# A change to a kernel

A Trainium2 kernel in raw Bass. Each change is traced through the code before it is run; then its result is given, and at the end why.

## The inputs

From the reference program:

~~~python
kernel_name = 'mk_xattn_ffn_d2_seqx_r8_58e187'
~~~

The reference program's inputs, by name, type and shape:

~~~text
x: float32 [32, 64, 256]
ctx_1024: float32 [32, 64, 128]
L0_xattn_Wq: float32 [256, 256]
L0_xattn_bq: float32 [256]
L0_xattn_Wk: float32 [128, 256]
L0_xattn_bk: float32 [256]
L0_xattn_Wv: float32 [128, 256]
L0_xattn_bv: float32 [256]
L0_xattn_Wkv_dca: float32 [128, 512]
L0_xattn_bkv_dca: float32 [512]
L0_xattn_qn_w: float32 [16]
L0_xattn_qn_b: float32 [16]
L0_xattn_kn_w: float32 [16]
L0_xattn_kn_b: float32 [16]
L0_xattn_kn_dca_w: float32 [16]
L0_xattn_kn_dca_b: float32 [16]
L0_xattn_Wo: float32 [256, 256]
L0_xattn_bo: float32 [256]
L0_ffn_gate_w: float32 [256, 768]
L0_ffn_up_w: float32 [256, 768]
L0_ffn_down_w: float32 [768, 256]
L0_ffn_gate_scale: float32 [768]
L0_ffn_up_scale: float32 [768]
L0_ffn_down_scale: float32 [256]
L1_xattn_Wq: float32 [256, 2048]
L1_xattn_Wk: float32 [128, 2048]
L1_xattn_Wv: float32 [128, 2048]
L1_xattn_Wo: float32 [2048, 256]
L1_xattn_gq: float32 [128]
L1_xattn_gk: float32 [128]
L1_ffn_w_gating: float32 [2, 256, 1024]
L1_ffn_w_linear: float32 [1024, 256]
~~~

## The kernel

This version passes the check below. Parts that the changes do not touch are left out, as marked.

~~~python
from contextlib import ExitStack
import numpy as np
import concourse.bass as bass
from concourse import mybir
F32 = mybir.dt.float32
F32R = mybir.dt.float32r
BF16 = mybir.dt.bfloat16
F8 = mybir.dt.float8e4
U32 = mybir.dt.uint32
U16 = mybir.dt.uint16
ALU = mybir.AluOpType
ACT = mybir.ActivationFunctionType
AX = mybir.AxisListType
P = 128
B, S, D, CD = 32, 64, 256, 128
ROWS = B * S
NT = ROWS // P
KD = D // P
PER = P // S
H = 16
# ... lines 21 to 23 left out
MAIN = S - DCA
QK_EPS = 1e-6
SCALE0 = HD0 ** -0.5
PAD = 32
# ... lines 28 to 30 left out
J0 = I0 // P
GT = 4
GR = GT * P
NG = NT // GT
EARLY = {3: (0,), 4: (1,), 5: (2, 3)}
# ... lines 36 to 45 stand in the diff
W1_COLS = KD * H * DH + H * DH
W2_COLS = KD * 2 * I1 + J1 * D
W_CHUNK = 256
W0_CHUNKS = W0_COLS // W_CHUNK
W_PIECE = 1024
W_PIECES = W1_COLS // W_PIECE
NU = NP * NS
# ... lines 53 to 55 left out
def after(eng, sem, count):
    if isinstance(count, int) and count <= 0:
        return
    eng.wait_ge(sem, count)
def run_steps(eng, first, loop_first, loop_last, last, unroll, step):
    for i in range(first, loop_first):
        step(i, i % unroll)
    with eng.Fori(loop_first, loop_last - unroll + 1, unroll) as reg:
        for k in range(unroll):
# ... lines 65 to 81 stand in the diff
    for g in range(first, 1):
        for j in range(steps):
            step(g, j, j % 2)
    with eng.Fori(1, NG - 1, 1) as g:
        for j in range(steps):
# ... lines 87 to 93 left out
def live(i, n):
    return not isinstance(i, int) or 0 <= i < n
def build(nc, A, out):
    x_dram = A["x"].rearrange("b s d -> (b s) d").rearrange("(t p) d -> p t d", p=P)
    out_dram = out.rearrange("b s d -> (b s) d").rearrange("(t p) d -> p t d", p=P)
    ctx_rows = A["ctx_1024"].rearrange("b s d -> (b s) d")
    ctx_dram = ctx_rows.rearrange("(t p) d -> t p d", p=P)
    root = ExitStack()
    with root:
        def sb(stack, name, shape, dt=F32):
            return stack.enter_context(nc.sbuf_tensor(name, shape, dt))
        def sem(name):
            return root.enter_context(nc.semaphore(name))
        bank = [root.enter_context(nc.psum_tensor(f"bank{k}", [P, 512], F32)) for k in range(8)]
        x_sb = sb(root, "x_sb", [P, NT, D])
        ident = sb(root, "ident", [P, P])
        ones_col = sb(root, "ones_col", [P, 1])
        three_half = sb(root, "three_half", [P, 1])
        row_stats = sb(root, "row_stats", [P, NT, 2])
        row_bn = sb(root, "row_bn", [P, NT, 6])
        row_rstd = sb(root, "row_rstd", [P, NT, 1])
        row_u = sb(root, "row_u", [P, NT])
        row_v = sb(root, "row_v", [P, NT])
        rnd = sb(root, "rnd", [P, 2, W_CHUNK])
        gate_sc = sb(root, "gate_sc", [P, J0])
        up_sc = sb(root, "up_sc", [P, J0])
        down_sc = sb(root, "down_sc", [P, D])
        gq_gk = sb(root, "gq_gk", [P, 2])
        w2 = sb(root, "w2", [P, W2_COLS], BF16)
# ... lines 123 to 128 left out
        w1_hi = sb(root, "w1_hi", [P, W1_COLS], F32R)
        w1_lo = sb(root, "w1_lo", [P, W1_COLS], F32R)
        w1_q = [w[:, 0:KD * H * DH].rearrange("p (k n) -> p k n", k=KD) for w in (w1_hi, w1_lo)]
        w1_k = [w[:, KD * H * DH:W1_COLS] for w in (w1_hi, w1_lo)]
# ... lines 133 to 137 left out
        m_lo = sb(root, "m_lo", [P, H, D], F32R)
        c_xhat = sb(root, "c_xhat", [P, 2, D])
# ... lines 140 to 165 left out
        v_blk = sb(sa, "v_blk", [P, 2, PER, H // 2, 2 * HD0])
        prob = sb(sa, "prob", [P, 2, H, S])
# ... lines 168 to 174 left out
        xT_hi = sb(root, "xT_hi", [P, KD, ROWS], F32R)
        xT_lo = sb(root, "xT_lo", [P, KD, ROWS], F32R)
# ... lines 177 to 188 left out
        m_hi = sb(sm, "m_hi", [P, H, D], F32R)
        sv = ExitStack()
        wv_raw = w1_raw[:, 0:H * DH].rearrange("p (h n) -> p h n", h=H)
        wo_raw = w1_raw[:, H * DH:H * (DH + D)].rearrange("p (h n) -> p h n", h=H)
        wvT = sb(sv, "wvT", [P, 4, CD])
# ... lines 194 to 206 stand in the diff
        sums = sb(sc, "sums", [P, 2, 2 * HC])
        half1 = sb(sc, "half1", [P, 2 * HC])
        rstd1 = sb(sc, "rstd1", [P, 2, 2 * HC])
        tmp1 = sb(sc, "tmp1", [P, 2 * HC])
        pr = sb(sc, "pr", [P, 2, HC, S])
# ... lines 212 to 220 stand in the diff
        sm.close()
        sd = ExitStack()
        xT8 = sb(sd, "xT8", [P, KD, ROWS], F8)
        d_xhat = sb(sd, "d_xhat", [P, 2, D])
        gate_b = sb(sd, "gate_b", [P, 2, GR], BF16)
# ... lines 226 to 263 left out
        gate_done, up_done, down_done = sem("gate_done"), sem("up_done"), sem("down_done")
        silu_ready, hid_ready, hid_hi_ready, hid_lo_ready = sem("silu_ready"), sem("hid_ready"), sem("hid_hi_ready"), sem("hid_lo_ready")
        f_scaled, f_updated = sem("f_scaled"), sem("f_updated")
        piece_in = [sem(f"piece_in{n}") for n in range(W_PIECES)]
        w2_magic, w2_added, w2_ready = sem("w2_magic"), sem("w2_added"), sem("w2_ready")
# ... lines 269 to 274 stand in the diff
        k_done, k_sq_ready, k_sum_ready, k_scaled = sem("k_done"), sem("k_sq_ready"), sem("k_sum_ready"), sem("k_scaled")
# ... lines 276 to 283 stand in the diff
        z_done, z_hi_ready, z_lo_ready, out_done, c_updated = [
            sem(n) for n in ("z_done", "z_hi_ready", "z_lo_ready", "out_done", "c_updated")]
        d_xhat_ready, dT_done, dT_ready = sem("d_xhat_ready"), sem("dT_done"), sem("dT_ready")
        d_gate_done, d_up_done, d_down_done = sem("d_gate_done"), sem("d_up_done"), sem("d_down_done")
        gate_b_ready, gelu_ready, up_b_ready, hid_b_ready, hid8_ready = [
# ... lines 289 to 291 left out
        k_bank = (bank[1], bank[7])
        block = root.enter_context(nc.Block())
# ... lines 294 to 296 left out
        BIAS_DMAS = 4 + PER * (4 + 2 + 4)
        RS_N = 6 + GUESS_N + NEWT_N
        def clip_u(n):
            return min(n, NU) if isinstance(n, int) else n
        def clip(n):
            return min(n, NT) if isinstance(n, int) else n
        def newton_steps(eng, done, base, y, half, tmp, first=0, last=NEWT_N):
            for n in range(first, last, 4):
                if n:
                    eng.wait_ge(done, base + n)
                eng.tensor_tensor(tmp, y, y, ALU.mult).then_inc(done, 1)
                eng.wait_ge(done, base + n + 1)
                eng.tensor_tensor(tmp, tmp, half, ALU.mult).then_inc(done, 1)
                eng.wait_ge(done, base + n + 2)
                eng.tensor_tensor(tmp, three_half[:, :].to_broadcast(tmp.shape), tmp, ALU.subtract).then_inc(done, 1)
                eng.wait_ge(done, base + n + 3)
                eng.tensor_tensor(y, y, tmp, ALU.mult).then_inc(done, 1)
        def first_guess(eng, done, base, half, var_sum, scale, eps, y):
            eng.tensor_scalar(half, var_sum, scale * 0.5, eps * 0.5, ALU.mult, ALU.add).then_inc(done, 1)
            eng.tensor_scalar(y, var_sum, scale, eps, ALU.mult, ALU.add).then_inc(done, 1)
            eng.wait_ge(done, base + 2)
            eng.tensor_scalar(y.bitcast(U32), y.bitcast(U32), 1, None, ALU.logical_shift_right).then_inc(done, 1)
            eng.wait_ge(done, base + 3)
            eng.tensor_scalar(y.bitcast(U32), y.bitcast(U32), -1.0, RSQRT_MAGIC, ALU.mult, ALU.add).then_inc(done, 1)
        def weights_in(eng, g, j):
            u, chunks = J0 * g + j, W_PIECE // W_CHUNK
            if isinstance(g, int):
                if u % chunks == 0:
                    eng.wait_ge(piece_in[u // chunks], 2 * 16)
# ... lines 326 to 358 left out
        def _(sp):
# ... lines 360 to 399 left out
            sp.dma_start(up_sc[:, :], A["L0_ffn_up_scale"].rearrange("(j p) -> p j", p=P),
                         allow_slow_non_contiguous=True).then_inc(sc_in, 16)
            sp.dma_start(down_sc[:, :], A["L0_ffn_down_scale"].partition_broadcast(P)).then_inc(sc_in, 16)
            def step(i, k):
                t = i + 1
                if live(t, NT) and live(t - 2, NT):
                    sp.wait_ge(xT_done, t - 1)
                    sp.dma_start(a_ctx[:, (k + 1) % 2, :], ctx_dram[t]).then_inc(ctx_in[(k + 1) % 2], 16)
            run_steps(sp, A_FIRST, A_LOOP0, A_LOOP1, A_LAST, 2, step)
            sp.wait_ge(x_updated, NT)
# ... lines 410 to 412 left out
            for piece in range(W_PIECES):
                cols = slice(piece * W_PIECE, (piece + 1) * W_PIECE)
                half = slice(piece % 2 * W_PIECE, (piece % 2 + 1) * W_PIECE)
                sp.dma_start(w1_raw[:, cols], wide[piece // 2][:, half]).then_inc(piece_in[piece], 16)
                if piece < 2 * KD:
                    sp.dma_start(w2_raw[:, cols], gu[piece]).then_inc(piece_in[piece], 16)
                else:
                    js = slice((piece - 2 * KD) * J1 // 2, (piece - 2 * KD + 1) * J1 // 2)
                    sp.dma_start(w2_raw[:, cols].rearrange("p (j n) -> p j n", n=D), down[:, js, :]).then_inc(piece_in[piece], 16)
            sp.wait_ge(w1_lo_ready, H * DH // W_CHUNK)
            sp.dma_start(wv_raw, A["L1_xattn_Wv"].rearrange("p (h n) -> p h n", h=H)).then_inc(wvo_in, 16)
            for half in range(2):
                hs = slice(half * H // 2, (half + 1) * H // 2)
                sp.wait_ge(w1_lo_ready, (H * DH + (half + 1) * H // 2 * D) // W_CHUNK)
                sp.dma_start(wo_raw[:, hs, :], A["L1_xattn_Wo"].rearrange("(h p) n -> p h n", p=P)[:, hs, :]).then_inc(wvo_in, 16)
            for n, name in enumerate(("gq", "gk")):
                sp.dma_start(gq_gk[:, n:n + 1], A["L1_xattn_" + name].rearrange("(p n) -> p n", n=1)).then_inc(g_in, 16)
            sp.wait_ge(m_lo_ready, H // 2)
# ... lines 431 to 436 stand in the diff
                sp.wait_ge(cT_done, p - 1)
                sp.wait_ge(ctx_split, p - 1)
                load(p, p % 2)
            for g in range(NG):
                rows = slice(GT * g, GT * (g + 1))
                sp.wait_ge(d_updated, GT * (g + 1))
                sp.dma_start(out_dram[:, rows, :], x_sb[:, rows, :]).then_inc(stored, 16)
            sp.wait_ge(stored, NG * 16)
        @block.gpsimd
        def _(pool):
            pool.memset(ident[:, :], 0.0).then_inc(consts, 1)
            pool.memset(ones_col[:, :], 1.0).then_inc(consts, 1)
            pool.memset(three_half[:, :], 1.5).then_inc(consts, 1)
            pool.wait_ge(consts, 3)
            pool.affine_select(out=ident[:, :], in_=ident[:, :], compare_op=ALU.not_equal, fill=1.0,
# ... lines 452 to 458 left out
            def step(i, k):
                par, nxt = k % 2, (k + 1) % 2
                t = i + 1
                if live(t, NT):
                    pool.wait_ge(xhat_ready, t + 1)
                    pool.tensor_tensor(x_sb[:, t, :], x_sb[:, t, :], bo_bc[:, :], ALU.add).then_inc(x_biased, 1)
                t = i
                if live(t, NT):
                    pool.wait_ge(scaled, t + 1)
                    after(pool, t_done, t - 1)
                    for s in range(2):
                        heads = qk_norm[:, s * H:(s + 1) * H, :]
                        pool.tensor_tensor(heads, heads, ln_w[:, s, :].unsqueeze(1).to_broadcast([P, H, HD0]),
                                           ALU.mult).then_inc(affine, 1)
                    for s in range(2):
                        pool.wait_ge(affine, AFF_N * t + 1 + s)
                        pool.tensor_tensor(
                            qk_pad[:, par, s, :, :, 0:HD0].rearrange("p c g d -> p g c d"),
                            qk_norm[:, s * H:(s + 1) * H, :].rearrange("p (g c) d -> p g c d", g=GRP),
                            ln_b[:, s, :].unsqueeze(1).unsqueeze(1).to_broadcast([P, GRP, NCH, HD0]),
                            ALU.add).then_inc(affine, 1)
                c = i
                if live(c, W0_CHUNKS):
                    pool.wait_ge(magic_steps, 2 * c + 2)
                    cols = bass.ds(c * W_CHUNK, W_CHUNK)
                    magic = rnd[:, par, :]
                    pool.tensor_tensor(w0_raw[:, cols], w0_raw[:, cols], magic, ALU.add).then_inc(w0_steps, 1)
                    pool.wait_ge(w0_steps, 2 * c + 1)
                    pool.tensor_tensor(w0[:, cols], w0_raw[:, cols], magic, ALU.subtract).then_inc(w0_steps, 1)
                t = i - 1
                if live(t, NT):
                    pool.wait_ge(inv_ready, t + 1)
                    for seg, (lo, hi) in enumerate(((0, MAIN), (MAIN, S))):
                        pool.tensor_tensor(prob[:, nxt, :, lo:hi], prob[:, nxt, :, lo:hi],
                                           sinv[:, nxt, seg, :].unsqueeze(2).to_broadcast([P, H, hi - lo]), ALU.mult).then_inc(prob_ready, 1)
# ... lines 494 to 498 left out
            def step(g, j, par):
                u = J0 * g + j
                cols = bass.ds(u * W_CHUNK, W_CHUNK)
                pool.wait_ge(w2_magic, 2 * (u + 1))
                pool.tensor_tensor(w2_raw[:, cols], w2_raw[:, cols], rnd[:, par, :], ALU.add).then_inc(w2_added, 1)
                pool.wait_ge(w2_added, u + 1)
                pool.tensor_tensor(w2[:, cols], w2_raw[:, cols], rnd[:, par, :], ALU.subtract).then_inc(w2_ready, 1)
# ... lines 506 to 513 stand in the diff
                if live(u, NU):
                    pool.wait_ge(p_shifted, u + 1)
                    pool.wait_ge(newton1, NEWT_N * i)
                    pool.tensor_tensor(pr[:, par, :, :], pr[:, par, :, :],
                                       rstd1[:, 1 - par, HC:2 * HC].unsqueeze(2).to_broadcast([P, HC, S]), ALU.mult).then_inc(p_scaled, 1)
# ... lines 519 to 528 stand in the diff
            dve.wait_ge(x_first, 16)
            for t in range(GT):
                dve.bn_stats(row_bn[:, t, :], x_sb[:, t, :]).then_inc(row_steps, 1)
            def centre(base, views, sums):
                n = len(views)
                for view, total in zip(views, sums):
                    dve.tensor_reduce(total, view, AX.X, ALU.add).then_inc(centred, 1)
                dve.wait_ge(centred, base + n)
                dve.tensor_scalar(qk_mean[:, :], qk_mean[:, :], 1.0 / HD0, None, ALU.mult).then_inc(centred, 1)
                if n > 1:
                    dve.tensor_scalar(qk_half[:, :], qk_half[:, :], 1.0 / HD0, None, ALU.mult).then_inc(centred, 1)
                dve.wait_ge(centred, base + n + (2 if n > 1 else 1))
                for view, total in zip(views, sums):
                    dve.tensor_tensor(view, view, total.unsqueeze(2).to_broadcast(view.shape), ALU.subtract).then_inc(centred, 1)
# ... lines 543 to 550 left out
            dve.tensor_tensor(wkv_lo[:, :, 0, :].rearrange("p s (h d) -> p s h d", d=HD0), main,
                              wkv_hi[:, :, 0, :].bitcast(F32).rearrange("p s (h d) -> p s h d", d=HD0), ALU.subtract).then_inc(w_lo_ready, 1)
            dve.tensor_tensor(wkv_lo[:, :, 1, :], wraw[:, 2 * D:4 * D].rearrange("p (s n) -> p s n", s=2),
                              wkv_hi[:, :, 1, :].bitcast(F32), ALU.subtract).then_inc(w_lo_ready, 1)
            dve.tensor_tensor(wq_lo[:, :, :], wraw[:, 4 * D:6 * D].rearrange("p (k n) -> p k n", k=KD),
                              wq_hi[:, :, :].bitcast(F32), ALU.subtract).then_inc(w_lo_ready, 1)
            dve.wait_ge(zeros, 4)
            def normalised(t, k):
                after(dve, xT_done, t - 1)
                dve.tensor_scalar(a_xhat[:, k, :], x_sb[:, t, :], row_stats[:, t, 0:1], row_rstd[:, t, :],
                                  ALU.subtract, ALU.mult).then_inc(xhat_ready, 1)
            normalised(0, 0)
            def step(i, k):
                par, nxt = k % 2, (k + 1) % 2
                t = i - 1
                if live(t, NT):
                    dve.wait_ge(max_ready, 4 * (t + 1))
                    after(dve, pt_done, t - 1)
                    for c in range(2):
                        half = bank[5 + c][:, :].rearrange("p (h s) -> p h s", s=S)
                        hh = slice(c * H // 2, (c + 1) * H // 2)
# ... lines 572 to 582 left out
                if live(t, NT):
# ... lines 584 to 587 left out
                    for seg, (lo, hi) in enumerate(((0, MAIN), (MAIN, S))):
                        for cp in range(2):
                            keys = bank[0][:, D:D + P].rearrange("p (b s) -> p b s", b=PER)[:, :, lo:hi]
# ... lines 591 to 624 left out
                if live(t, NT):
                    dve.wait_ge(v_done, t + 1)
                    after(dve, o_done, t - 1)
                    for b in range(PER):
                        for odd in range(2):
                            half = slice(odd * S, (odd + 1) * S)
# ... lines 631 to 651 left out
                if live(t, NT):
                    dve.wait_ge(s_group, GRP * (t + 1))
                    after(dve, shifted, 4 * t)
                    for c in range(2):
                        half = bank[5 + c][:, :].rearrange("p (h s) -> p h s", s=S)
                        hh = slice(c * H // 2, (c + 1) * H // 2)
# ... lines 658 to 667 left out
            def transposed_lo(t, k):
                dve.wait_ge(fT_hi, t + 1)
                cols = bass.ds(t * P, P)
# ... lines 671 to 675 left out
            def xhat_lo(t, k):
                dve.wait_ge(cxT_hi, t + 1)
                cols = bass.ds(t * P, P)
# ... lines 679 to 684 left out
            def step(g, j, par):
# ... lines 686 to 702 left out
                cols = bass.ds(u * W_CHUNK, W_CHUNK)
                weights_in(dve, g, j)
                dve.wait_ge(w1_hi_ready, u + 1)
                dve.tensor_tensor(w1_lo[:, cols], w1_raw[:, cols], w1_hi[:, cols].bitcast(F32), ALU.subtract).then_inc(w1_lo_ready, 1)
# ... lines 707 to 715 left out
            def group_output(g):
                for b in range(2):
# ... lines 718 to 721 left out
                    rows = x_sb[:, bass.ds(GT * g + 2 * b, 2), :]
                    dve.tensor_tensor(y_tmp[:, :, :], two, down_sc[:, :].unsqueeze(1).to_broadcast([P, 2, D]), ALU.mult).then_inc(f_scaled, 1)
                    dve.wait_ge(f_scaled, 2 * g + b + 1)
                    dve.tensor_tensor(rows, y_tmp[:, :, :], rows, ALU.add).then_inc(f_updated, 2)
# ... lines 726 to 731 left out
            for n in range(H // 2):
                dve.wait_ge(m_hi_ready, n + 1)
                dve.tensor_tensor(m_lo[:, 2 * n:2 * n + 2, :].rearrange("p h n -> p (h n)"), bank[1 + n % 2][:, :],
                                  m_hi[:, 2 * n:2 * n + 2, :].bitcast(F32).rearrange("p h n -> p (h n)"), ALU.subtract).then_inc(m_lo_ready, 1)
            dve.wait_ge(m_lo_ready, H // 2)
            dve.memset(sums[:, :, :], 1.0).then_inc(sums_set, 1)
            dve.wait_ge(sums_set, 1)
            dve.wait_ge(g_in, 2 * 16)
            dve.tensor_tensor(gk_q[:, :], gq_gk[:, 0:1], gq_gk[:, 1:2], ALU.mult).then_inc(g_ready, 1)
            for t in range(NT - GT, NT + 1):
                if t < NT:
                    xhat(t, t % 2, c_xhat)
                if t > NT - GT:
# ... lines 745 to 754 stand in the diff
                if live(u, NU):
                    dve.wait_ge(newton1, NEWT_N * (u + 1))
                    after(dve, kT_done, u - 1)
                    dve.tensor_tensor(k_sc[:, 1 - par, :, :], k_bank[1 - par][:, :].rearrange("p (h n) -> p h n", n=DH),
                                      rstd1[:, 1 - par, 0:HC].unsqueeze(2).to_broadcast([P, HC, DH]), ALU.mult).then_inc(k_scaled, 1)
                if live(i, NU):
                    dve.wait_ge(k_sq_ready, i + 1)
                    dve.tensor_reduce(sums[:, par, 0:HC], k_sq[:, :, :], AX.X, ALU.add).then_inc(k_sum_ready, 1)
                if live(i, NU + 1):
                    dve.wait_ge(k_sum_ready, clip_u(i + 1))
                    after(dve, q_sum_ready, i)
                    after(dve, p_scaled, i - 2)
# ... lines 767 to 776 stand in the diff
                    dve.tensor_tensor(z_lo[:, :, :].rearrange("p h n -> p (h n)"), bank[5][:, :],
# ... lines 778 to 807 stand in the diff
                dve.wait_ge(out_done, NS * (p + 1))
                tiles = bass.ds(2 * p, 2)
                dve.tensor_tensor(x_sb[:, tiles, :], bank[6][:, :].rearrange("p (a n) -> p a n", a=2), x_sb[:, tiles, :], ALU.add).then_inc(c_updated, 1)
# ... lines 811 to 817 stand in the diff
                after(dve, dT_done, t - 1)
                dve.tensor_scalar(d_xhat[:, k, :], x_sb[:, t, :], row_stats[:, t, 0:1], row_rstd[:, t, :],
                                  ALU.subtract, ALU.mult).then_inc(d_xhat_ready, 1)
            for t in range(GT):
# ... lines 822 to 831 left out
            def hidden8(u, par):
                dve.wait_ge(gelu_ready, u + 1)
                dve.tensor_tensor(hid_b[:, par, :], gelu_b[:, par, :], up_b[:, par, :], ALU.mult).then_inc(hid_b_ready, 1)
# ... lines 835 to 838 left out
                dve.tensor_scalar(h_magic_b[:, :], h_pow[:, :], E4M3_LEAST, E4M3_IN_BF16, ALU.max, ALU.mult).then_inc(h_steps, 1)
                dve.wait_ge(h_steps, 3 * u + 2)
                dve.tensor_tensor(h_sum[:, :], hid_b[:, par, :], h_magic_b[:, :], ALU.add).then_inc(h_steps, 1)
                dve.wait_ge(h_steps, 3 * u + 3)
                after(dve, d_down_done, u - 1)
                dve.tensor_tensor(hid8[:, par, :], h_sum[:, :], h_magic_b[:, :], ALU.subtract).then_inc(hid8_ready, 1)
            def group_output8(g):
                for b in range(2):
# ... lines 847 to 850 left out
                    rows = x_sb[:, bass.ds(GT * g + 2 * b, 2), :]
                    dve.tensor_copy(y_b[:, :, :], two).then_inc(d_rounded_y, 1)
                    dve.wait_ge(d_rounded_y, 2 * g + b + 1)
                    dve.tensor_tensor(rows, y_b[:, :, :], rows, ALU.add).then_inc(d_updated, 2)
# ... lines 855 to 858 left out
        def _(act):
# ... lines 860 to 865 left out
            def step(i, k):
                par, nxt = k % 2, (k + 1) % 2
                t = i + 1
                if live(t, NT):
# ... lines 870 to 872 left out
                    keys = bank[0][:, D:D + P].rearrange("p (b s) -> p b s", b=PER)
# ... lines 874 to 901 left out
                if live(t, NT):
                    act.wait_ge(pt_done, t + 1)
                    after(act, o_done, t)
                    for s in range(2):
                        act.activation(probT[:, 4 * s:4 * s + 4, :].rearrange("p c n -> p (c n)"), bank[3 + s][:, :], ACT.Copy).then_inc(pt_evac, 1)
            run_steps(act, A_FIRST, A_LOOP0, A_LOOP1, A_LAST, 2, step)
            def transposed_hi(t, k):
                act.wait_ge(fT_done, t + 1)
                act.activation(xT_hi[:, :, bass.ds(t * P, P)], bank[6 + k][:, 0:D].rearrange("p (k n) -> p k n", k=KD), ACT.Copy).then_inc(fT_hi, 1)
            def xhat_hi(t, k):
                act.wait_ge(cxT_done, t + 1)
                act.activation(xT_hi[:, :, bass.ds(t * P, P)], bank[6 + k][:, 0:D].rearrange("p (k n) -> p k n", k=KD), ACT.Copy).then_inc(cxT_hi, 1)
            for t in range(GT):
                transposed_hi(t, t % 2)
            def hidden_hi(u, par):
                act.wait_ge(hid_ready, u + 1)
                after(act, down_done, u - 1)
                act.activation(hid_hi[:, par, :], hid[:, par, :], ACT.Copy).then_inc(hid_hi_ready, 1)
            def step(g, j, par):
# ... lines 921 to 932 left out
                cols = bass.ds(u * W_CHUNK, W_CHUNK)
                act.activation(w1_hi[:, cols], w1_raw[:, cols], ACT.Copy).then_inc(w1_hi_ready, 1)
            run_groups(act, J0, 0, step)
            hidden_hi(NG * J0 - 1, 1)
            for n in range(H // 2):
                if n % 2 == 0:
                    act.wait_ge(wvT_done, n // 2 + 1)
                    after(act, m_done, n)
                    act.activation(wvT[:, :, :].rearrange("p h n -> p (h n)"), bank[0][:, :], ACT.Copy).then_inc(wvT_ready, 1)
                act.wait_ge(m_done, n + 1)
                act.activation(m_hi[:, 2 * n:2 * n + 2, :].rearrange("p h n -> p (h n)"), bank[1 + n % 2][:, :], ACT.Copy).then_inc(m_hi_ready, 1)
            for t in range(NT - GT, NT):
# ... lines 945 to 951 stand in the diff
                par = s % 2
                if live(i, NU):
# ... lines 954 to 959 stand in the diff
                    after(act, s_done, u - 1)
                    act.activation(kT[:, 1 - par, :, :].rearrange("p h n -> p (h n)"), bank[2][:, :], ACT.Copy, scale=gk_q[:, :]).then_inc(kT_ready, 1)
                u = i - 2
# ... lines 963 to 990 stand in the diff
            for t in range(GT):
                transposed_evac(t, t % 2)
            def step(g, j, par):
                u = J1 * g + j
                act.wait_ge(d_gate_done, u + 1)
                after(act, gelu_ready, u - 1)
                act.activation(gate_b[:, par, :], bank[par][:, :], ACT.Copy).then_inc(gate_b_ready, 1)
                act.wait_ge(d_up_done, u + 1)
                after(act, hid_b_ready, u - 1)
                act.activation(up_b[:, par, :], bank[2 + par][:, :], ACT.Copy).then_inc(up_b_ready, 1)
# ... lines 1001 to 1010 left out
        def three(out_, w, v, start, stop, last_of=None):
            (wh, wl), (vh, vl) = w, v
            nc.tensor.matmul(out_, wh, vh, start=start, stop=False)
            nc.tensor.matmul(out_, wh, vl, start=False, stop=False)
            return nc.tensor.matmul(out_, wl, vh, start=False, stop=stop)
        def each_once(cT):
            return cT.rearrange("p b c s -> p (b c s)")[:, S:3 * S]
        @block.tensor
        def _(pe):
# ... lines 1020 to 1022 left out
            def step(i, k):
# ... lines 1024 to 1087 left out
                if live(t, NT):
                    pe.wait_ge(t_evac, 2 * (t + 1))
                    after(pe, shifted, 4 * t)
                    for g in (0, 2, 1, 3):
                        rows = slice(g * PAD, (g + 1) * PAD)
# ... lines 1093 to 1136 left out
            def step(g, j, par):
                u = J0 * g + j
                rows = bass.ds(g * GR, GR)
# ... lines 1140 to 1162 left out
            for n in range(H // 2):
                if n % 2 == 0:
                    after(pe, wvT_ready, n // 2)
                    for hh in range(4):
                        last = nc.tensor.transpose(bank[0][:, hh * P:(hh + 1) * P], wv_raw[:, 2 * n + hh, :], ident[:, :])
                    last.then_inc(wvT_done, 1)
                    pe.wait_ge(wvT_ready, n // 2 + 1)
                after(pe, m_lo_ready, n - 1)
# ... lines 1171 to 1174 left out
            pe.wait_ge(m_lo_ready, H // 2)
            for t in range(NT - GT, NT):
                after(pe, cxT_lo, t - 1)
                xhat_T(t, t % 2, t % 2, c_xhat)
            pe.wait_ge(cxT_lo, NT)
# ... lines 1180 to 1199 stand in the diff
                    pe.wait_ge(pT_lo_ready, u + 1)
# ... lines 1201 to 1271 stand in the diff
                after(pe, dT_ready, t - 1)
                for kk in range(KD):
                    last = nc.tensor.transpose(bank[6 + k][:, kk * P:(kk + 1) * P], d_xhat[:, k, kk * P:(kk + 1) * P], ident[:, :])
                last.then_inc(dT_done, 1)
            for t in range(GT):
                transposed8(t, t % 2)
            def down8(g, j, par):
# ... lines 1279 to 1282 left out
                for r in range(GT):
                    last = nc.tensor.matmul(bank[4 + r // 2][:, (r % 2) * D:(r % 2 + 1) * D],
                                            hid8[:, par, r * P:(r + 1) * P], w2_down[:, j, :],
                                            start=j == 0 and r % 2 == 0, stop=j == J1 - 1, skip_group_check=True)
                last.then_inc(d_down_done, 1)
            def step(g, j, par):
                u = J1 * g + j
                rows = bass.ds(g * GR, GR)
                if j == 0:
                    pe.wait_ge(dT_ready, GT * (g + 1))
                for s, (done, free) in enumerate(((d_gate_done, gate_b_ready), (d_up_done, up_b_ready))):
                    after(pe, free, u - 1)
                    for kk in range(KD):
                        last = nc.tensor.matmul(bank[2 * s + par][:, :], w2_gu[:, kk, s, j * P:(j + 1) * P], xT8[:, kk, rows],
                                                start=kk == 0, stop=kk == KD - 1)
# ... lines 1298 to 1325 left out
~~~

## The check

Each version is built for the chip and then run in the instruction-level simulator with its race detector on. The run must end, and the outputs must be finite and agree with the reference within bounds. A version can fail by a data race, a semaphore race, a deadlock, NaN or inf, wrong values, a read of memory that it has not written, or a refusal by the build. The simulator fills memory that was never written with NaN and refuses most reads of bytes that still belong to an earlier tile.

## Change 1, to the kernel above

~~~diff
--- before.py
+++ after.py
@@ -36,10 +36,10 @@
 DH = 128
 RMS_EPS = 1e-5
 SCALE1 = DH ** -0.5
-HS = 2
-HC = 2 * HS
+HC = 4
+TS = H // HC
 NP = NT // 2
-NS = H // HS
+NS = 2 * TS
 I1 = 1024
 J1 = I1 // P
 W0_COLS = KD * 2 * I0 + J0 * D
@@ -65,17 +65,14 @@
             step(reg + k, (loop_first + k) % unroll)
     for i in range(loop_last, last):
         step(i, i % unroll)
-def run_units(eng, step, pair):
+def run_units(step, pair):
     def one_pair(p, pp):
         for s in range(NS):
             if s == 1:
                 pair(p, pp)
             step(p, NS * p + s, s, pp)
-    one_pair(0, 0)
-    with eng.Fori(1, NP - 2, 2) as p:
-        for n in range(2):
-            one_pair(p + n, 1 - n)
-    one_pair(NP - 1, 1)
+    for p in range(NP):
+        one_pair(p, p % 2)
     for s in range(4):
         step(NP, NU + s, s, 0)
 def run_groups(eng, steps, first, step):
@@ -194,13 +191,15 @@
         sv.close()
         sc = ExitStack()
         c_ctx = sb(sc, "c_ctx", [P, 2, 2, CD])
-        c_ctx_hi = sb(sc, "c_ctx_hi", [P, 2, 2, CD], F32R)
-        c_ctx_lo = sb(sc, "c_ctx_lo", [P, 2, 2, CD], F32R)
+        k_ctx = sb(sc, "k_ctx", [P, 2, 2, PER, CD])
+        c_ctx_hi = sb(sc, "c_ctx_hi", [P, 2, 2, PER, CD], F32R)
+        c_ctx_lo = sb(sc, "c_ctx_lo", [P, 2, 2, PER, CD], F32R)
         c_cT_hi = sb(sc, "c_cT_hi", [P, 2, 2, P], F32R)
         c_cT_lo = sb(sc, "c_cT_lo", [P, 2, 2, P], F32R)
         gk_q = sb(sc, "gk_q", [P, 1])
         qT = sb(sc, "qT", [P, 2, HC, P])
-        q_sq = sb(sc, "q_sq", [P, 2, HC, P])
+        q_rows = sb(sc, "q_rows", [P, HC, DH])
+        q_sq = sb(sc, "q_sq", [P, HC, DH])
         k_sq = sb(sc, "k_sq", [P, HC, DH])
         k_sc = sb(sc, "k_sc", [P, 2, HC, DH])
         kT = sb(sc, "kT", [P, 2, HC, P])
@@ -212,9 +211,9 @@
         pmax = sb(sc, "pmax", [P, HC])
         psums = sb(sc, "psums", [P, HC])
         pinv = sb(sc, "pinv", [P, 2, HC])
-        p_blk = sb(sc, "p_blk", [P, 2, HC, P])
-        pT_hi = sb(sc, "pT_hi", [P, HC, P], F32R)
-        pT_lo = sb(sc, "pT_lo", [P, HC, P], F32R)
+        p_n = sb(sc, "p_n", [P, 2, HC, S])
+        pT_hi = sb(sc, "pT_hi", [P, HC // 2, P], F32R)
+        pT_lo = sb(sc, "pT_lo", [P, HC // 2, P], F32R)
         z_hi = sb(sc, "z_hi", [P, HC, P], F32R)
         z_lo = sb(sc, "z_lo", [P, HC, P], F32R)
         sc.close()
@@ -269,6 +268,7 @@
         wvo_in, g_in = sem("wvo_in"), sem("g_in")
         wvT_done, wvT_ready, m_done, m_hi_ready, m_lo_ready = sem("wvT_done"), sem("wvT_ready"), sem("m_done"), sem("m_hi_ready"), sem("m_lo_ready")
         c_ctx_in = [sem("c_ctx_in0"), sem("c_ctx_in1")]
+        k_ctx_in = [sem("k_ctx_in0"), sem("k_ctx_in1")]
         g_ready, sums_set = sem("g_ready"), sem("sums_set")
         c_xhat_ready, cxT_done, cxT_hi, cxT_lo = sem("c_xhat_ready"), sem("cxT_done"), sem("cxT_hi"), sem("cxT_lo")
         cT_done, cT_hi, cT_lo, ctx_split = sem("cT_done"), sem("cT_hi"), sem("cT_lo"), sem("ctx_split")
@@ -276,8 +276,9 @@
         q_done, qT_ready, q_sq_ready, q_sum_ready = sem("q_done"), sem("qT_ready"), sem("q_sq_ready"), sem("q_sum_ready")
         guess1, newton1 = sem("guess1"), sem("newton1")
         s_done = sem("s_done")
-        ctx_hi_ready, blk_zero = sem("ctx_hi_ready"), sem("blk_zero")
-        kT_done, kT_ready, sq_done = sem("kT_done"), sem("kT_ready"), sem("sq_done")
+        ctx_hi_ready = sem("ctx_hi_ready")
+        kT_done, kT_ready = sem("kT_done"), sem("kT_ready")
+        q_copied, qT_done = sem("q_copied"), sem("qT_done")
         pmax_ready, p_shifted, p_scaled, p_exp, psum_ready, pinv_ready, p_ready = [
             sem(n) for n in ("pmax_ready", "p_shifted", "p_scaled", "p_exp", "psum_ready", "pinv_ready", "p_ready")]
         pT_done, pT_hi_ready, pT_lo_ready = sem("pT_done"), sem("pT_hi_ready"), sem("pT_lo_ready")
@@ -431,6 +432,9 @@
             def load(p, pp):
                 rows = ctx_rows[p * 2 * P:(p + 1) * 2 * P, :].rearrange("(a r) d -> r a d", a=2)
                 sp.dma_start(c_ctx[:, pp, :, :], rows).then_inc(c_ctx_in[pp], 16)
+                keys = ctx_rows[p * 2 * P:(p + 1) * 2 * P, :].rearrange("(a b r) d -> r a b d", a=2, b=PER)
+                for half in range(2):
+                    sp.dma_start(k_ctx[half * S:(half + 1) * S, pp, :, :, :], keys).then_inc(k_ctx_in[pp], 16)
             load(0, 0)
             load(1, 1)
             for p in range(2, NP):
@@ -506,8 +510,6 @@
                 pool.wait_ge(hid_hi_ready, u + 1)
                 pool.tensor_tensor(hid_lo[:, par, :], hid[:, par, :], hid_hi[:, par, :].bitcast(F32), ALU.subtract).then_inc(hid_lo_ready, 1)
             run_groups(pool, J0, 0, step)
-            pool.wait_ge(m_lo_ready, H // 2)
-            pool.memset(p_blk[:], 0.0).then_inc(blk_zero, 1)
             def step(p, i, s, pp):
                 par = s % 2
                 u = i - 2
@@ -519,10 +521,16 @@
                 if live(i, NU + 1):
                     pool.wait_ge(guess1, GUESS_N * (i + 1))
                     newton_steps(pool, newton1, NEWT_N * i, rstd1[:, par, :], half1[:, :], tmp1[:, :])
+                u = i - 2
+                if live(u, NU):
+                    pool.wait_ge(pinv_ready, u + 1)
+                    after(pool, pT_done, u - 1)
+                    pool.tensor_tensor(p_n[:, par, :, :], pr[:, par, :, :],
+                                       pinv[:, par, :].unsqueeze(2).to_broadcast([P, HC, S]), ALU.mult).then_inc(p_ready, 1)
             def pair(p, pp):
                 pool.wait_ge(ctx_hi_ready, p + 1)
-                pool.tensor_tensor(c_ctx_lo[:, pp, :, :], c_ctx[:, pp, :, :], c_ctx_hi[:, pp, :, :].bitcast(F32), ALU.subtract).then_inc(ctx_split, 1)
-            run_units(pool, step, pair)
+                pool.tensor_tensor(c_ctx_lo[:, pp, :, :, :], k_ctx[:, pp, :, :, :], c_ctx_hi[:, pp, :, :, :].bitcast(F32), ALU.subtract).then_inc(ctx_split, 1)
+            run_units(step, pair)
         @block.vector
         def _(dve):
             dve.wait_ge(consts, 4)
@@ -745,10 +753,9 @@
                     xhat_lo(t - 1, (t - 1) % 2)
             def ctx_lo(p, pp):
                 dve.wait_ge(cT_hi, p + 1)
-                dve.tensor_tensor(c_cT_lo[:, pp, :, :], bank[2][:, 0:2 * P].rearrange("p (a n) -> p a n", a=2),
+                dve.tensor_tensor(c_cT_lo[:, pp, :, :], bank[1][:, 0:2 * P].rearrange("p (a n) -> p a n", a=2),
                                   c_cT_hi[:, pp, :, :].bitcast(F32), ALU.subtract).then_inc(cT_lo, 1)
             ctx_lo(0, 0)
-            dve.wait_ge(blk_zero, 1)
             def step(p, i, s, pp):
                 par = s % 2
                 u = i - 1
@@ -767,10 +774,6 @@
                     first_guess(dve, guess1, GUESS_N * i, half1[:, :], sums[:, par, :], 1.0 / DH, RMS_EPS, rstd1[:, par, :])
                 if s == 4 and live(i - 5, NU):
                     output(p - 1)
-                u = i - 2
-                if live(u, NU):
-                    dve.wait_ge(p_exp, u + 1)
-                    dve.tensor_reduce(psums[:, :], pr[:, par, :, :], AX.X, ALU.add).then_inc(psum_ready, 1)
                 u = i - 4
                 if live(u, NU):
                     dve.wait_ge(z_hi_ready, u + 1)
@@ -778,30 +781,27 @@
                                       z_hi[:, :, :].bitcast(F32).rearrange("p h n -> p (h n)"), ALU.subtract).then_inc(z_lo_ready, 1)
                 u = i - 2
                 if live(u, NU):
+                    dve.wait_ge(p_exp, u + 1)
+                    dve.tensor_reduce(psums[:, :], pr[:, par, :, :], AX.X, ALU.add).then_inc(psum_ready, 1)
                     dve.wait_ge(psum_ready, u + 1)
+                    after(dve, p_ready, 1 * (u - 1))
                     dve.reciprocal(pinv[:, par, :], psums[:, :]).then_inc(pinv_ready, 1)
-                    dve.wait_ge(pinv_ready, u + 1)
-                    after(dve, pT_done, u - 1)
-                    for b in range(PER):
-                        q = slice(b * S, (b + 1) * S)
-                        dve.tensor_tensor(p_blk[q, par, :, q], pr[q, par, :, :],
-                                          pinv[q, par, :].unsqueeze(2).to_broadcast([S, HC, S]), ALU.mult).then_inc(p_ready, 1)
-                u = i - 3
-                if live(u, NU):
-                    dve.wait_ge(pT_hi_ready, u + 1)
-                    dve.tensor_tensor(pT_lo[:, :, :], bank[4][:, :].rearrange("p (c n) -> p c n", n=P),
-                                      pT_hi[:, :, :].bitcast(F32), ALU.subtract).then_inc(pT_lo_ready, 1)
-                if live(i, NU):
-                    dve.wait_ge(sq_done, i + 1)
-                    dve.tensor_copy(sums[:, 1 - par, HC:2 * HC], bank[3][:, HC * S:HC * S + HC]).then_inc(q_sum_ready, 1)
                 u = i - 1
                 s4 = bank[3][:, 0:HC * S].rearrange("p (h s) -> p h s", s=S)
                 if live(u, NU):
                     dve.wait_ge(s_done, u + 1)
                     dve.tensor_reduce(pmax[:, :], s4, AX.X, ALU.max).then_inc(pmax_ready, 1)
                     dve.wait_ge(pmax_ready, u + 1)
-                    after(dve, p_ready, 2 * (u - 1))
+                    after(dve, p_ready, 1 * (u - 1))
                     dve.tensor_tensor(pr[:, 1 - par, :, :], s4, pmax[:, :].unsqueeze(2).to_broadcast([P, HC, S]), ALU.subtract).then_inc(p_shifted, 1)
+                if live(i, NU):
+                    dve.wait_ge(q_sq_ready, i + 1)
+                    dve.tensor_reduce(sums[:, 1 - par, HC:2 * HC], q_sq[:, :, :], AX.X, ALU.add).then_inc(q_sum_ready, 1)
+                u = i - 3
+                if live(u, NU):
+                    dve.wait_ge(pT_hi_ready, u + 1)
+                    dve.tensor_tensor(pT_lo[:, :, :], bank[4][:, 0:HC // 2 * P].rearrange("p (c n) -> p c n", n=P),
+                                      pT_hi[:, :, :].bitcast(F32), ALU.subtract).then_inc(pT_lo_ready, 1)
                 if s == 5 and live(i + 3, NU):
                     ctx_lo(p + 1, 1 - pp)
             def output(p):
@@ -811,7 +811,7 @@
                 dve.wait_ge(c_updated, p + 1)
                 for a in range(2):
                     dve.bn_stats(row_bn[:, 2 * p + a, :], x_sb[:, 2 * p + a, :]).then_inc(row_steps, 1)
-            run_units(dve, step, lambda p, pp: None)
+            run_units(step, lambda p, pp: None)
             row_rstd_of(dve, 8, 3, 0, NT - GT)
             output(NP - 1)
             def transposed8(t, k):
@@ -945,7 +945,7 @@
                 xhat_hi(t, t % 2)
             def ctx_hi(p, pp):
                 act.wait_ge(cT_done, p + 1)
-                act.activation(c_cT_hi[:, pp, :, :].rearrange("p a n -> p (a n)"), bank[2][:, 0:2 * P], ACT.Copy).then_inc(cT_hi, 1)
+                act.activation(c_cT_hi[:, pp, :, :].rearrange("p a n -> p (a n)"), bank[1][:, 0:2 * P], ACT.Copy).then_inc(cT_hi, 1)
             ctx_hi(0, 0)
             act.wait_ge(g_ready, 1)
             def step(p, i, s, pp):
@@ -954,6 +954,11 @@
                     act.wait_ge(k_done, i + 1)
                     after(act, k_sum_ready, i)
                     act.activation(k_sq[:, :, :].rearrange("p h n -> p (h n)"), k_bank[par][:, :], ACT.Square).then_inc(k_sq_ready, 1)
+                u = i - 4
+                if live(u, NU):
+                    act.wait_ge(z_done, u + 1)
+                    after(act, out_done, u)
+                    act.activation(z_hi[:, :, :].rearrange("p h n -> p (h n)"), bank[5][:, :], ACT.Copy).then_inc(z_hi_ready, 1)
                 u = i - 1
                 if live(u, NU):
                     act.wait_ge(kT_done, u + 1)
@@ -963,28 +968,27 @@
                 if live(u, NU):
                     act.wait_ge(p_scaled, u + 1)
                     act.activation(pr[:, par, :, :], pr[:, par, :, :], ACT.Exp, scale=SCALE1).then_inc(p_exp, 1)
-                u = i - 4
-                if live(u, NU):
-                    act.wait_ge(z_done, u + 1)
-                    after(act, out_done, u)
-                    act.activation(z_hi[:, :, :].rearrange("p h n -> p (h n)"), bank[5][:, :], ACT.Copy).then_inc(z_hi_ready, 1)
                 if live(i, NU):
                     act.wait_ge(q_done, i + 1)
-                    after(act, sq_done, i - 1)
-                    act.activation(q_sq[:, par, :, :].rearrange("p h n -> p (h n)"), bank[0][:, :], ACT.Square).then_inc(q_sq_ready, 1)
-                    after(act, s_done, i - 1)
-                    act.activation(qT[:, par, :, :].rearrange("p h n -> p (h n)"), bank[0][:, :], ACT.Copy).then_inc(qT_ready, 1)
+                    after(act, qT_done, i)
+                    act.activation(q_rows[:, :, :].rearrange("p h n -> p (h n)"), bank[0][:, :], ACT.Copy).then_inc(q_copied, 1)
+                    after(act, q_sum_ready, i)
+                    act.activation(q_sq[:, :, :].rearrange("p h n -> p (h n)"), bank[0][:, :], ACT.Square).then_inc(q_sq_ready, 1)
                 if s == 5 and live(i + 3, NU):
                     ctx_hi(p + 1, 1 - pp)
                 u = i - 3
                 if live(u, NU):
                     act.wait_ge(pT_done, u + 1)
                     after(act, z_done, u)
-                    act.activation(pT_hi[:, :, :].rearrange("p c n -> p (c n)"), bank[4][:, :], ACT.Copy).then_inc(pT_hi_ready, 1)
+                    act.activation(pT_hi[:, :, :].rearrange("p c n -> p (c n)"), bank[4][:, 0:HC // 2 * P], ACT.Copy).then_inc(pT_hi_ready, 1)
+                if live(i, NU):
+                    act.wait_ge(qT_done, i + 1)
+                    after(act, s_done, i - 1)
+                    act.activation(qT[:, par, :, :].rearrange("p h n -> p (h n)"), bank[2][:, :], ACT.Copy).then_inc(qT_ready, 1)
             def pair(p, pp):
-                act.wait_ge(c_ctx_in[pp], 8 * (p - pp) + 16)
-                act.activation(c_ctx_hi[:, pp, :, :], c_ctx[:, pp, :, :], ACT.Copy).then_inc(ctx_hi_ready, 1)
-            run_units(act, step, pair)
+                act.wait_ge(k_ctx_in[pp], 16 * (p - pp) + 32)
+                act.activation(c_ctx_hi[:, pp, :, :, :], k_ctx[:, pp, :, :, :], ACT.Copy).then_inc(ctx_hi_ready, 1)
+            run_units(step, pair)
             def transposed_evac(t, k):
                 act.wait_ge(dT_done, t + 1)
                 act.activation(xT8[:, :, bass.ds(t * P, P)], bank[6 + k][:, 0:D].rearrange("p (k n) -> p k n", k=KD), ACT.Copy, saturate=False).then_inc(dT_ready, 1)
@@ -1180,20 +1184,22 @@
             def ctx_T(p, pp):
                 pe.wait_ge(c_ctx_in[pp], 8 * (p - pp) + 16)
                 for a in range(2):
-                    last = nc.tensor.transpose(bank[2][:, a * P:(a + 1) * P], c_ctx[:, pp, a, :], ident[:, :])
+                    last = nc.tensor.transpose(bank[1][:, a * P:(a + 1) * P], c_ctx[:, pp, a, :], ident[:, :])
                 last.then_inc(cT_done, 1)
             ctx_T(0, 0)
             def step(p, i, s, pp):
                 par = s % 2
+                a, g = divmod(s, TS)
+                za, zg = divmod((s - 4) % NS, TS)
                 if live(i, NU):
                     if s == 0:
                         pe.wait_ge(cT_lo, p + 1)
+                    if s == 6:
+                        pe.wait_ge(cT_lo, min(p + 2, NP))
                     after(pe, k_scaled, i - 1)
-                    cols = slice(s * HS * DH, (s + 1) * HS * DH)
-                    for a in range(2):
-                        last = three(k_bank[par][:, a * HS * DH:(a + 1) * HS * DH], (c_cT_hi[:, pp, a, :], c_cT_lo[:, pp, a, :]),
-                                     (w1_k[0][:, cols], w1_k[1][:, cols]), True, True)
-                    last.then_inc(k_done, 1)
+                    cols = slice(g * HC * DH, (g + 1) * HC * DH)
+                    three(k_bank[par][:, :], (c_cT_hi[:, pp, a, :], c_cT_lo[:, pp, a, :]),
+                          (w1_k[0][:, cols], w1_k[1][:, cols]), True, True).then_inc(k_done, 1)
                 u = i - 4
                 if live(u, NU):
                     zp = 1 - pp if s < 4 else pp
@@ -1201,71 +1207,69 @@
                     if s == 4:
                         pe.wait_ge(ctx_split, p + 1)
                     after(pe, z_lo_ready, u)
-                    for a in range(2):
-                        couples = slice(a * HS, (a + 1) * HS)
-                        last = three(bank[5][:, a * HS * P:(a + 1) * HS * P].rearrange("p (c n) -> p c n", n=P),
-                                     (c_ctx_hi[:, zp, a, :], c_ctx_lo[:, zp, a, :]), (pT_hi[:, couples, :], pT_lo[:, couples, :]), True, True)
+                    for half in range(2):
+                        rows = slice(half * S, (half + 1) * S)
+                        for b in range(PER):
+                            q = slice(b * S, (b + 1) * S)
+                            last = three(bank[5][:, :].rearrange("p (c h n) -> p c h n", h=2, n=P)[:, :, half, q],
+                                         (c_ctx_hi[rows, zp, za, b, :], c_ctx_lo[rows, zp, za, b, :]), (pT_hi[rows, :, q], pT_lo[rows, :, q]), True, True)
                     last.then_inc(z_done, 1)
                 u = i - 1
                 if live(u, NU):
                     pe.wait_ge(k_scaled, u + 1)
-                    after(pe, kT_ready, u)
-                    if s == 6:
-                        pe.wait_ge(cT_lo, min(p + 2, NP) if isinstance(p, int) else p + 2)
+                    pe.wait_ge(qT_ready, u + 1)
                     for n in range(HC):
                         last = nc.tensor.transpose(bank[2][:, n * P:(n + 1) * P], k_sc[:, 1 - par, n, :], ident[:, :])
                     last.then_inc(kT_done, 1)
                 if live(i, NU):
-                    after(pe, qT_ready, i)
-                    rows = bass.ds(p * 2 * P, 2 * P)
-                    for hh in range(HS):
-                        h = HS * s + hh
-                        for kk in range(KD):
-                            last = three(bank[0][:, hh * 2 * P:(hh + 1) * 2 * P], tuple(w[:, kk, h * DH:(h + 1) * DH] for w in w1_q),
-                                         (xT_hi[:, kk, rows], xT_lo[:, kk, rows]), kk == 0, kk == KD - 1)
+                    after(pe, q_sq_ready, i)
+                    rows = bass.ds((2 * p + a) * P, P)
+                    cols = slice(g * HC * DH, (g + 1) * HC * DH)
+                    for kk in range(KD):
+                        last = three(bank[0][:, :], (xT_hi[:, kk, rows], xT_lo[:, kk, rows]),
+                                     (w1_q[0][:, kk, cols], w1_q[1][:, kk, cols]), kk == 0, kk == KD - 1)
                     last.then_inc(q_done, 1)
                 if s == 5 and live(i + 3, NU):
-                    pe.wait_ge(kT_ready, i)
+                    pe.wait_ge(k_scaled, i)
                     ctx_T(p + 1, 1 - pp)
                 u = i - 1
                 if live(u, NU):
                     pe.wait_ge(kT_ready, u + 1)
                     pe.wait_ge(qT_ready, u + 1)
                     after(pe, p_shifted, u)
-                    pe.wait_ge(q_sum_ready, i)
                     for n in range(HC):
                         for b in range(PER):
                             q = slice(b * S, (b + 1) * S)
-                            last = nc.tensor.matmul(bank[3][q, n * S:(n + 1) * S], qT[:, 1 - par, n % HS * 2 + n // HS, q],
+                            last = nc.tensor.matmul(bank[3][q, n * S:(n + 1) * S], qT[:, 1 - par, n, q],
                                                     kT[:, 1 - par, n, q], start=True, stop=True)
                     last.then_inc(s_done, 1)
                 u = i - 3
                 if live(u, NU):
-                    pe.wait_ge(p_ready, 2 * (u + 1))
+                    pe.wait_ge(p_ready, 1 * (u + 1))
                     after(pe, pT_lo_ready, u)
-                    for n in range(HC):
-                        last = nc.tensor.transpose(bank[4][:, n * P:(n + 1) * P], p_blk[:, 1 - par, n, :], ident[:, :])
+                    for c in range(HC // 2):
+                        last = nc.tensor.transpose(bank[4][:, c * P:(c + 1) * P],
+                                                   p_n[:, 1 - par, 2 * c:2 * c + 2, :].rearrange("p h s -> p (h s)"), ident[:, :])
                     last.then_inc(pT_done, 1)
                 if live(i, NU):
-                    pe.wait_ge(q_sq_ready, i + 1)
-                    after(pe, p_shifted, i - 1)
+                    pe.wait_ge(q_copied, i + 1)
+                    after(pe, kT_ready, i)
                     for n in range(HC):
-                        last = nc.tensor.matmul(bank[3][:, HC * S + n:HC * S + n + 1], q_sq[:, par, n % HS * 2 + n // HS, :], ones_col[:, :], start=True, stop=True)
-                    last.then_inc(sq_done, 1)
+                        last = nc.tensor.transpose(bank[2][:, n * P:(n + 1) * P], q_rows[:, n, :], ident[:, :])
+                    last.then_inc(qT_done, 1)
                 u = i - 4
                 if live(u, NU):
-                    z_step = (s - 4) % NS
                     pe.wait_ge(z_lo_ready, u + 1)
-                    if z_step == 0:
+                    if s == 4:
                         after(pe, c_updated, p)
                     for n in range(HC):
-                        h = HS * z_step + n % HS
+                        h = HC * zg + n
                         for m, (z, w) in enumerate(((z_hi, m_hi), (z_hi, m_lo), (z_lo, m_hi))):
-                            last = nc.tensor.matmul(bank[6][:, n // HS * D:(n // HS + 1) * D], z[:, n, :], w[:, h, :],
-                                                    start=z_step == 0 and n == 0 and m == 0,
-                                                    stop=z_step == NS - 1 and n % HS == HS - 1 and m == 2, skip_group_check=True)
+                            last = nc.tensor.matmul(bank[6][:, za * D:(za + 1) * D], z[:, n, :], w[:, h, :],
+                                                    start=s == 4 and n == 0 and m == 0,
+                                                    stop=zg == TS - 1 and n == HC - 1 and m == 2, skip_group_check=True)
                     last.then_inc(out_done, 1)
-            run_units(pe, step, lambda p, pp: None)
+            run_units(step, lambda p, pp: None)
             pe.wait_ge(w2_ready, NG * J0)
             def transposed8(t, k):
                 pe.wait_ge(d_xhat_ready, t + 1)
~~~

### Trace

1. Hunks in order.
- Constants: HC=4, TS=4, NS=8. NP=8 and NU=64 are unchanged in value.
- `run_units` becomes a Python loop over 8 pairs.
- Buffers: `k_ctx` is new, `c_ctx_hi/lo` gain a PER axis, `q_rows` is new, `q_sq` is single, `p_blk` becomes `p_n`, and `pT_hi/lo` are halved.
- Semaphores: `k_ctx_in`, `q_copied` and `qT_done` come; `blk_zero` and `sq_done` go.
- SP: two more loads per pair.
- Pool: the memset goes; the `p_n` multiply comes; `c_ctx_lo` is made from `k_ctx`.
- DVE: `ctx_lo` reads bank 1; the reductions are reordered; the q sums come from `q_sq`.
- ACT: `ctx_hi` reads bank 1; the q copy and square come from bank 0; qT comes from bank 2.
- PE: K, Q, z, the scores, pT, qT and the output product are reindexed.

2. Loop parameters. Pair p uses pp = p%2. The old loop gave p=1 pp 1 and p=2 pp 0, and the tail `step(NP, NU + s, s, 0)` has 8%2=0. The slots agree. `8 * (p - pp) + 16` gives 16, 16, 32, ... as before.

3. `k_ctx` loads. Each load adds 2*16 to `k_ctx_in[pp]`; ACT waits `16 * (p - pp) + 32`, which is 32 at p=0 and 1, 64 at p=2, and 128 at p=7. The full count is taken each time. Can load(2) overwrite data still being read? SP waits ctx_split >= 1, which follows the Pool read of pair 0, and that follows `ctx_hi_ready`, the ACT read. Both halves [0:64] and [64:128] are written, so no byte is unwritten. The source shape [64,2,2,128] matches the destination.

4. Space. HI/LO grow by 2 KiB each and `k_ctx` adds 4 KiB; `p_n` saves 2 KiB, the pT pair saves 2 KiB, and q is even. The net is +4 KiB per partition. The total cannot be formed from the printed lines.

5. Bank 1 for the context transpose. At s=5 (i=8p+5), K(i) uses bank 7. Bank 1 held K(i-1), and `pe.wait_ge(k_scaled, i)` covers its last reader; the square precedes it through the sums. K(i+1) at s=6 writes bank 1 after `cT_lo` >= min(p+2, 8), so after both ACT and DVE reads. At p=7 no ctx_T is issued and the wait is 8, which was reached at p=6. The first ctx_T follows m_lo_ready 8. Closed.

6. Bank 2 has two users. kT(i-1) transposes wait `qT_ready` >= i, so the qT copy of unit i-1 has been read. qT(i) transposes wait `kT_ready` >= i, so kT(i-1) has been read. The two alternate with no gap.

7. Bank 0 and the q buffers. Q(i) waits q_sq_ready i; the copy of i-1 was waited through q_copied before its transposes. `q_rows` is rewritten after qT_done i and `q_sq` after q_sum_ready i. qT[par] waits s_done i-1, which covers score unit i-2, the slot's last reader.

8. Probability buffers. Pool writes p_n[par] for u=i-2 after pT_done u-1, hence unit u-2. DVE rewrites pr[1-par] for u=i-1 after p_ready u-1, hence its previous holder u-2. pinv has the same bound. The increment per unit is now 1, and all three waits use factor 1. `psums` is rewritten only after p_exp of the next unit. That exp follows Pool's scale, which stands behind the multiply that waited pinv_ready.

9. Deadlock, middle step i=20. PE: K(20), z(16), kT(19), Q(20), scores(19), pT(17), qT(20), out(16). ACT: square K(20), z_hi(16), kT(19), exp(18), copy and square Q(20), pT_hi(17), qT(20). DVE: k_sc(19), sum K(20), guess(20), output(1), z_lo(16), psum and pinv(18), shift(19), q sum(20), pT_lo(17).
- exp(18) needs p_scaled(18), which needs newton 19 and shift 18; both are from step 19.
- pT(17) needs p_n(17), Pool step 19.
- qT(20) needs q_copied(20) and kT_ready(19), both reached.
- z(16) needs pT_lo(16), step 19.
- At i=0 the guarded waits vanish; at i=67 only z(63) and out(63) remain. No cycle appears.

10. Arithmetic of z. The transpose of `p_n[..., 2c:2c+2, :]` as [P,128] puts head 2c+half, key s on partition half*64+s. The context copy with the same half and batch b is the stationary operand; the output view `[:, :, half, q]` is [128,2,64] and the moving `pT_hi[rows, :, q]` is [64,2,64]. Head 2c+half lands in the matching slot of z. Each `three` finishes before the next start clears the bank's bits, so values hold in program order. In the output product, bank 6 starts only at s=4, n=0, m=0; tile a=1 overwrites cleared bits.

11. The z matmuls on the array. `rows = slice(half * S, (half + 1) * S)` gives K=64 operands starting at partition 0 for half 0 and at 64 for half 1, so they occupy different row tiles. Every one writes `bank[5][:, :]` over all 128 partitions, so bank and quadrants are the same. Is there something between the last half-0 matmul (b=1) and the first half-1 matmul? The only increment is `last.then_inc(z_done, 1)` after both halves; the waits (pT_lo_ready, ctx_split, z_lo_ready) stand before both. The Trainium skill's PSUM page says different row tiles may not access one PSUM bank at the same time and that software must synchronise them. The TensorE page says matmuls on different row groups run concurrently, about 4 ns apart. Queue order alone does not separate these.

12. Does disjointness of columns help? Half 0 writes columns of slot h=0 and half 1 those of h=1, but the collision goes by bank × quadrant, so it does not. Worse, the half-1 start clears the whole bank's bits while half 0's last accumulating product may be in flight. The old z product used K=128 throughout, one row tile. The phase A scores do use 32-row groups in banks 5 and 6, in order (0, 2, 1, 3) with a per-group count `s_group`. The lines that might wait between them are left out.

13. Neighbouring cases. Scores write bank 3 from K=128 operands to partition halves: these are column tiles with disjoint partitions, which the PSUM page allows. K, Q and the output product use all rows. Against z, the K=128 products before and after go to other banks (1 or 7 before, 2 after), so only the half-to-half boundary within bank 5 is exposed. It is met first at i=4, and again in every unit.

14. Weighing. Slots, semaphore counts, values and cyclic waits close. The remaining fault is the unsynchronised pair of row tiles in bank 5, present in all 64 units. The forecast is a PSUM bank conflict reported as a data race. The doubt left is whether the detector treats consecutive PE matmuls as ordered.

Verdict before the run: it fails with a data race (chance of passing: 32 in 100).

### Result

The version failed with a data race.

~~~text
PsumBankConflict: PSUM bank conflict (core 0): PE WRITE(bank5) and the earlier PE WRITE(bank5) both use PSUM bank 5, partitions 0-31, and nothing orders them: the earlier instruction is PE instruction #2101 and engine PE is only synchronized with PE instructions through #2088. PSUM collision: two Tensor Engine matmuls from different row tiles (stationary operands at SBUF partitions 0 and 64, tiling mode 64x128) write the same PSUM bank quadrant (partitions 0-127 and 0-127) without ordering. The PE array runs different row tiles of one tiling mode concurrently; on trn2 this is NRT error 1004 (PSUM_COLLISION) at 4 or more fp32 columns per matmul and silently wrong sums at 1-2 columns.
Prior Instruction I-10996 :  PE Matmult out=[dt.float32@bank5_set+64:[[512, 128], [256, 2], [1, 64]]] in=[dt.float32r@pT_hi_set+64:[[256, 64], [128, 2], [1, 64]], dt.float32r@c_ctx_lo_set+128:[[1024, 64], [1, 128]]] start_tensor_calc=False stop_tensor_calc=True tile_size=(64, 128) tile_position=(0, 0) 
Current Instruction I-10997 :  PE Matmult out=[dt.float32@bank5_set+128:[[512, 128], [256, 2], [1, 64]]] in=[dt.float32r@pT_hi_set+16384:[[256, 64], [128, 2], [1, 64]], dt.float32r@c_ctx_hi_set+65536:[[1024, 64], [1, 128]]] start_tensor_calc=True stop_tensor_calc=False tile_size=(64, 128) tile_position=(64, 0) 
~~~

## Trying a fix

Step 11 found this: the earlier write, #2101, is half 0's last product at tile_position (0, 0), the current one half 1's first at (64, 0), both into bank5. PE is synchronized only through #2088. Half 1 needs a wait on half 0's completion; `z_lo_ready` already separates units.

~~~diff
--- before.py
+++ after.py
@@ -280,4 +280,5 @@
         kT_done, kT_ready = sem("kT_done"), sem("kT_ready")
         q_copied, qT_done = sem("q_copied"), sem("qT_done")
+        z_half = sem("z_half")
         pmax_ready, p_shifted, p_scaled, p_exp, psum_ready, pinv_ready, p_ready = [
             sem(n) for n in ("pmax_ready", "p_shifted", "p_scaled", "p_exp", "psum_ready", "pinv_ready", "p_ready")]
@@ -1214,4 +1215,7 @@
                             last = three(bank[5][:, :].rearrange("p (c h n) -> p c h n", h=2, n=P)[:, :, half, q],
                                          (c_ctx_hi[rows, zp, za, b, :], c_ctx_lo[rows, zp, za, b, :]), (pT_hi[rows, :, q], pT_lo[rows, :, q]), True, True)
+                        if half == 0:
+                            last.then_inc(z_half, 1)
+                            pe.wait_ge(z_half, u + 1)
                     last.then_inc(z_done, 1)
                 u = i - 1
~~~

The last half-0 matmul raises `z_half` to u + 1 on completion, and PE takes that count before the first half-1 matmul, so the two row tiles no longer meet in bank 5. The wait depends only on matmuls already issued, so it adds no cycle, and `z_done` keeps one increment per unit. One more semaphore is taken, of a total not printed. Steps after i=4 have not run yet and may hide a second fault, though their counts close. Chance of passing: 85 in 100.

The patched version passed the check.

The pass confirms that the wait on `z_half` cures the fault: half 1's first matmul now follows the completion of half 0's last, in every unit. It shows no second fault behind the first. The patched version was not run on a chip. The patch gives up the overlap of the two row tiles at that boundary and takes one more semaphore; the split into halves and the rest of the change stay.

## Why change 1 failed

The rule is on the Trainium skill's PSUM page: different row tiles may not access one bank at the same time, and software must order them. Before the change the z product was K=128 throughout, a single row tile, so queue order was enough.

A chip would be harmed. Each matmul writes 2 × 64 = 128 fp32 columns, and the page measured error 1004 at 4 or more.

The trace in hindsight. The forecast before the first run was right. Step 11 decided it, and step 12 rightly rejected disjoint columns.

Step 13 is false in part: "1 or 7 before, 2 after". For units 60 to 63 (i=64 to 67) no K product runs, and the product before z is the output product in bank 6. After units 61 and 62 comes the pT transpose in bank 4, and after 63 the output product in bank 6. None is bank 5, so its conclusion stands.

The result settles step 14's doubt: the detector does not take queue order on PE as ordering row tiles. Step 12's remark on the phase A scores rests on left-out lines and stays open. Step 4 could form no space total, but the build did not refuse.

To carry over. When matmuls run on different row tiles, as when a K=128 matmul is split into K=64 matmuls at partitions 0 and 64, check that no two of them from different row tiles write one PSUM bank and 32-partition quadrant without a wait on the earlier one's completion between them; disjoint columns are not enough.
